# Limiting how many edge-window gathers the GpSimd queue keeps in flight during the preparation phase

A Trainium2 kernel in raw Bass, reviewed for correctness before it was run.

## The reference

~~~python
import numpy as np
import jax
import jax.numpy as jnp
def _softmax(x, axis=-1):
    return jax.nn.softmax(x, axis=axis)
def _gelu(x):
    return jax.nn.gelu(x, approximate=True)
def _silu(x):
    return jax.nn.silu(x)
def _sigmoid(x):
    return jax.nn.sigmoid(x)
def _layernorm(x, axis=-1, eps=1e-05):
    m = jnp.mean(x, axis=axis, keepdims=True)
    v = jnp.var(x, axis=axis, keepdims=True)
    return (x - m) / jnp.sqrt(v + eps)
def _scatter_add(tgt, idx, src, axis=0):
    return tgt.at[idx].add(src)
def _segment_sum(src, seg, n):
    return jax.ops.segment_sum(src, seg, n)
kernel_name = 'mk_gnn_ffn_d1_gnn_r8_2c04f7'
def setup_inputs(seed: int=0):
    np.random.seed(seed)
    _w = jnp.asarray
    def _rec_inputs():
        import jax
        import jax.numpy as jnp
        _gk = jax.random.key(seed)
        x = -0.0002117 + 1 * jax.random.normal(jax.random.fold_in(_gk, 1), (6250, 256), jnp.float32)
        src = jax.random.randint(jax.random.fold_in(_gk, 2), (200000,), 0, 6250, jnp.int32)
        dst = jax.random.randint(jax.random.fold_in(_gk, 3), (200000,), 0, 6250, jnp.int32)
        _o = jnp.argsort(dst, stable=True)
        src = src[_o]
        dst = dst[_o]
        return (x, src, dst)
    x, src, dst = _rec_inputs()
    def _L0_gnn_setup():
        import jax, jax.numpy as jnp
        import numpy as np
        N_NODES = 12500
        N_EDGES = 200000
        HIDDEN = 256
        N_LAYERS = 2
        key = jax.random.key(seed)
        k = jax.random.split(key, 7)
        x = jax.random.normal(k[0], (N_NODES, HIDDEN), dtype=jnp.float32)
        edge_index = jax.random.randint(k[1], (2, N_EDGES), 0, N_NODES, dtype=jnp.int64)
        s = 1.0 / np.sqrt(HIDDEN)
        W = jax.random.uniform(k[2], (N_LAYERS, HIDDEN, HIDDEN), jnp.float32, -s, s)
        b = jax.random.uniform(k[3], (N_LAYERS, HIDDEN), jnp.float32, -s, s)
        resW = jax.random.uniform(k[4], (HIDDEN, HIDDEN), jnp.float32, -s, s)
        resb = jax.random.uniform(k[5], (HIDDEN,), jnp.float32, -s, s)
        return {'x': x, 'edge_index': edge_index, 'W': W, 'b': b, 'resW': resW, 'resb': resb}
    _L0_gnn_all = _L0_gnn_setup()
    _L0_gnn_in = {k: v for k, v in _L0_gnn_all.items() if k in ('W', 'b', 'resW', 'resb')}
    del _L0_gnn_all
    def _L0_ffn_setup():
        import jax, jax.numpy as jnp
        import numpy as np
        E, D, H, TOP_K = (6, 256, 256, 2)
        ROUTER_H = D // 2
        key = jax.random.key(seed)
        ks = jax.random.split(key, 12)
        s = 1.0 / np.sqrt(D)
        sh = 1.0 / np.sqrt(H)
        sr = 1.0 / np.sqrt(ROUTER_H)
        return {'features': jax.random.normal(ks[0], (8, 512, D), dtype=jnp.float32), 'router_w1': jax.random.uniform(ks[1], (D, ROUTER_H), jnp.float32, -s, s), 'router_b1': jnp.zeros((ROUTER_H,), jnp.float32), 'router_w2': jax.random.uniform(ks[2], (ROUTER_H, E), jnp.float32, -sr, sr), 'router_b2': jnp.zeros((E,), jnp.float32), 'expert_w1': jax.random.uniform(ks[3], (E, D, H), jnp.float32, -s, s), 'expert_b1': jnp.zeros((E, H), jnp.float32), 'expert_w2': jax.random.uniform(ks[4], (E, H, H), jnp.float32, -sh, sh), 'expert_b2': jnp.zeros((E, H), jnp.float32), 'expert_w3': jax.random.uniform(ks[5], (E, H, D), jnp.float32, -sh, sh), 'expert_b3': jnp.zeros((E, D), jnp.float32)}
    _L0_ffn_all = _L0_ffn_setup()
    _L0_ffn_in = {k: v for k, v in _L0_ffn_all.items() if k in ('router_w1', 'router_b1', 'router_w2', 'router_b2', 'expert_w1', 'expert_b1', 'expert_w2', 'expert_b2', 'expert_w3', 'expert_b3')}
    del _L0_ffn_all
    return {'x': x, 'src': src, 'dst': dst, 'L0_gnn_W': _L0_gnn_in['W'], 'L0_gnn_b': _L0_gnn_in['b'], 'L0_gnn_resW': _L0_gnn_in['resW'], 'L0_gnn_resb': _L0_gnn_in['resb'], 'L0_ffn_router_w1': _L0_ffn_in['router_w1'], 'L0_ffn_router_b1': _L0_ffn_in['router_b1'], 'L0_ffn_router_w2': _L0_ffn_in['router_w2'], 'L0_ffn_router_b2': _L0_ffn_in['router_b2'], 'L0_ffn_expert_w1': _L0_ffn_in['expert_w1'], 'L0_ffn_expert_b1': _L0_ffn_in['expert_b1'], 'L0_ffn_expert_w2': _L0_ffn_in['expert_w2'], 'L0_ffn_expert_b2': _L0_ffn_in['expert_b2'], 'L0_ffn_expert_w3': _L0_ffn_in['expert_w3'], 'L0_ffn_expert_b3': _L0_ffn_in['expert_b3']}
def reference(x, src, dst, L0_gnn_W, L0_gnn_b, L0_gnn_resW, L0_gnn_resb, L0_ffn_router_w1, L0_ffn_router_b1, L0_ffn_router_w2, L0_ffn_router_b2, L0_ffn_expert_w1, L0_ffn_expert_b1, L0_ffn_expert_w2, L0_ffn_expert_b2, L0_ffn_expert_w3, L0_ffn_expert_b3):
    import jax
    import jax.numpy as jnp
    def _L0_gnn_ref(x, edge_index, W, b, resW, resb):
        import jax, jax.numpy as jnp
        import numpy as np
        N_NODES = 12500
        N_EDGES = 200000
        HIDDEN = 256
        N_LAYERS = 2
        N = x.shape[0]
        loop = jnp.arange(N, dtype=edge_index.dtype)
        src = jnp.concatenate([edge_index[0], loop])
        dst = jnp.concatenate([edge_index[1], loop])
        ew = jnp.ones(src.shape[0], dtype=x.dtype)
        deg = jax.ops.segment_sum(ew, dst, num_segments=N)
        dis = jnp.where(deg > 0, jax.lax.rsqrt(jnp.where(deg > 0, deg, 1.0)), 0.0)
        norm = dis[src] * ew * dis[dst]
        for l in range(W.shape[0]):
            x_res = x
            h = x @ W[l]
            msg = norm[:, None] * h[src]
            agg = jax.ops.segment_sum(msg, dst, num_segments=N) + b[l]
            x = jax.nn.relu(agg + x_res @ resW + resb)
        return x
    def _L0_ffn_ref(features, router_w1, router_b1, router_w2, router_b2, expert_w1, expert_b1, expert_w2, expert_b2, expert_w3, expert_b3):
        import jax, jax.numpy as jnp
        import numpy as np
        E, D, H, TOP_K = (6, 256, 256, 2)
        ROUTER_H = D // 2
        rh = jax.nn.relu(features @ router_w1 + router_b1)
        expert_logits = jax.nn.softmax(rh @ router_w2 + router_b2, axis=-1)
        top_w, top_i = jax.lax.top_k(expert_logits, TOP_K)
        routing_weights = jax.nn.softmax(top_w, axis=-1)
        h1 = jax.nn.relu(jnp.einsum('bsd,edh->bseh', features, expert_w1) + expert_b1)
        h2 = jax.nn.relu(jnp.einsum('bseh,ehf->bsef', h1, expert_w2) + expert_b2)
        expert_out = jnp.einsum('bsef,efo->bseo', h2, expert_w3) + expert_b3
        sel = jnp.take_along_axis(expert_out, top_i[:, :, :, None], axis=2)
        combined = jnp.sum(sel * routing_weights[..., None], axis=2)
        return combined
    edge_index = jnp.stack([src, dst])
    x = x + _L0_gnn_ref(_layernorm(x, axis=-1), edge_index, L0_gnn_W, L0_gnn_b, L0_gnn_resW, L0_gnn_resb)
    x = x + _L0_ffn_ref(_layernorm(x, axis=-1)[None], L0_ffn_router_w1, L0_ffn_router_b1, L0_ffn_router_w2, L0_ffn_router_b2, L0_ffn_expert_w1, L0_ffn_expert_b1, L0_ffn_expert_w2, L0_ffn_expert_b2, L0_ffn_expert_w3, L0_ffn_expert_b3)[0]
    return x
_drawn_inputs = setup_inputs
def setup_inputs(seed=0):
    import zlib
    import numpy as np
    out = dict(_drawn_inputs(seed))
    spreads = {'L0_ffn_router_b1': (0.0, 0.1),
     'L0_ffn_router_b2': (0.0, 0.1),
     'L0_ffn_expert_b1': (0.0, 0.692),
     'L0_ffn_expert_b2': (0.0, 0.294),
     'L0_ffn_expert_b3': (0.0, 0.1)}
    factors = {}
    for name, (base, spread) in spreads.items():
        noise = np.random.default_rng([zlib.crc32(name.encode()), seed]).standard_normal(out[name].shape)
        drawn = base * np.exp(spread * noise) if base else spread * noise
        out[name] = jnp.asarray(drawn.astype(out[name].dtype))
    for name, factor in factors.items():
        out[name] = (out[name] * factor).astype(out[name].dtype)
    return out
~~~

## The kernel before

This version passed the check below.

Parts that the change does not touch are left out, as marked.

~~~python
from contextlib import ExitStack
import concourse.bass as bass
from concourse import mybir
P = 128
F32 = mybir.dt.float32
BF16 = mybir.dt.bfloat16
F16 = mybir.dt.float16
I32 = mybir.dt.int32
ALU = mybir.AluOpType
ACT = mybir.ActivationFunctionType
AX = mybir.AxisListType.X
EPS = 1e-5
FAR = 16384
LOW = 2048.0
OUTSIDE = float(1 << 20)
SCATTERS = 4
class Link:
    def __init__(self, engine, sem):
        self.engine, self.sem, self.count, self.trip = engine, sem, 0, None
    def loop(self, i, per):
        self.trip, self.per, self.start = i, per, self.count
    def end(self, trips):
# ... lines 23 to 169 left out
class Router:
    STEPS = 36
# ... lines 172 to 228 left out
    def fill_steps(self, dve):
        if self.k < self.STEPS:
            dve.sem_inc(self.step_done, self.STEPS - self.k)
    def make_ranks(self, dve):
        for e in range(self.experts):
# ... lines 234 to 302 left out
    def choices(self, dve, i, n, last):
# ... lines 304 to 311 left out
        if last:
            self.step(dve, nc.vector.tensor_scalar(self.pick[:, :, 0:n, :], self.pick[:, :, 0:n, :], self.real[:, 0:1], None, ALU.mult))
        dve.sem_inc(self.picks_ready, 1)
        nc.vector.tensor_tensor(top[:, 4, 0:n], top[:, 2, 0:n], top[:, 1, 0:n], ALU.subtract).then_inc(self.gap_ready, 1)
    def gap_exp(self, act, i, n):
# ... lines 317 to 351 left out
    def scatter(self, pool, i, b, n):
        pool.wait_ge(self.placed, i + 1)
        pool.sem_inc(self.passed, 1)
        rows, dim = self.rows, self.dim
        for o in range(n):
# ... lines 357 to 365 left out
def gnn_moe_kernel(nc, x, src, dst, gnn_w, gnn_b, res_w, res_b, router_w1, router_b1, router_w2, router_b2,
# ... lines 367 to 375 left out
    HEAD = 8
    HIST = 28
# ... lines 378 to 382 left out
    ROWS = 2 * P
    NB = (nodes + experts * (ROWS - 1)) // ROWS
# ... lines 385 to 387 left out
    EARLY = pairs - 4
    EARLY_BLOCKS = -(-((EARLY + 1) * 2 * P - experts * (ROWS - 1)) // ROWS)
    W_COLS = 3 * K2 * dim + 2 * K2 + dim
# ... lines 391 to 396 left out
    with ctx:
        scopes = [ctx]
        def sb(name, shape, dt):
            return scopes[-1].enter_context(nc.sbuf_tensor(name, shape, dt))
# ... lines 401 to 404 left out
        def psum(name):
            return ctx.enter_context(nc.psum_tensor(name, [P, 512], F32))
        def sem(name):
            return ctx.enter_context(nc.semaphore(name))
        shuffled_sems = []
        def own_sem(name):
            shuffled_sems.append(nc.alloc_semaphore(name=name))
# ... lines 412 to 442 left out
        res_table = [nc.dram_tensor(f"res_table{l}", (padded, dim), F32).ap() for l in range(layers)]
        parts_table = nc.dram_tensor("parts_table", (P, tiles, 2 * dim), F16).ap()
        x2_table = nc.dram_tensor("x2_table", (padded, dim), F32).ap()
        first_rows = nc.dram_tensor("first_rows", (table_rows, 4 + dim), F32).ap()
        second_rows = nc.dram_tensor("second_rows", (table_rows, dim + 2), F32).ap()
        first_out = nc.dram_tensor("first_out", (nodes, dim), F32).ap()
        expert_pack = nc.dram_tensor("expert_pack", (experts, P, W_COLS), F32).ap()
# ... lines 450 to 452 left out
        packed_edges = nc.dram_tensor("packed_edges", (P * cols,), I32).ap()
        counts_table = nc.dram_tensor("counts_table", (pairs, P, tiles * 2 * P), F16).ap()
# ... lines 455 to 484 left out
        onehot_hi = sb("onehot_hi", [P, 2, HIST // 2, tiles, 2], BF16)
        heads = sb("heads", [P, 2 * pairs], F32)
        total = sb("total", [P, 2 * pairs], F32)
        zeros = sb("zeros", [P, 2 * pairs], F32)
        start = sb("start", [P, 2 * pairs], F32)
        start_i = sb("start_i", [P, 2 * pairs], I32)
        node = sb("node", [P, 2 * pairs], F32)
        node_base = sb("node_base", [P, 2 * pairs], F32)
        deg = sb("deg", [P, 2 * pairs], F32)
        over = sb("over", [P, 2 * pairs], F32)
        BATCH = 10
        batches = 2 * pairs // BATCH
        edge_hi = sb("edge_hi", [P, BATCH, slots], I32)
        node_keys = sb("node_keys", [P, 2, 2, BATCH, slots], F32)
        rest = sb("rest", [P, 2, dim], F32)
        message_scale = sb("message_scale", [P, tiles], F32)
        root_room = sb("root_room", [P, 1], F32)
        bias_squares = sb("bias_squares", [P, dim], F32)
        norm = sb("norm", [P, 4], F32)
        bound = sb("bound", [P, layers], F32)
        power = sb("power", [P, 2, layers], I32)
        half_exp = sb("half_exp", [P, layers], I32)
        assert 2 * pairs % BATCH == 0 and BATCH % 2 == 0
        windows = onehot_lo[:, :, :, :, :].rearrange("p b s v j -> p (b s v j)").bitcast(I32)[:, 0:2 * pairs * slots].rearrange("p (t s) -> p t s", s=slots)
        inside = key_i[:, 0:BATCH * slots].bitcast(F32).rearrange("p (t s) -> p t s", s=slots)
        edge_lo = key_i[:, BATCH * slots:2 * BATCH * slots].rearrange("p (t s) -> p t s", s=slots)
        res_rows = parts[:, :, :].rearrange("p t d -> p (t d)").bitcast(F32).rearrange("p (t d) -> p t d", d=dim)
        SQUARES_AT = tiles - 2 * layers * K2
        w_squares = res_rows[:, SQUARES_AT:tiles, :].rearrange("p t d -> p (t d)").rearrange("p (l k d) -> p l k d", l=layers, k=K2)
        LOADS = ((0, 8), (8, 18), (18, 30), (30, tiles))
        GROUPS = ((0, 4), (4, 8), (8, 12), (12, 18), (18, 24), (24, 30), (30, 36), (36, 42), (42, tiles))
        assert len(GROUPS) == 9
        STORES = tiles // 7
        full = (tiles - 1) * P
        def group_of(t):
            return next(g for g, (a, b) in enumerate(GROUPS) if a <= t < b)
        def load_of(t):
            return next(n for n, (a, b) in enumerate(LOADS) if a <= t < b)
        x_loaded = [sem(f"x_loaded{n}") for n in range(len(LOADS))]
        dst_loaded = sem("dst_loaded")
        src_loaded = sem("src_loaded")
        res_w_loaded = sem("res_w_loaded")
        gnn_w_loaded = sem("gnn_w_loaded")
        first_w_loaded = sem("first_w_loaded")
        FIRST_W = 16 * (4 + 6 * experts)
        cleared = sem("cleared")
        consts_made = sem("consts_made")
        pool_link = sem("pool_link")
        prep_link = sem("prep_link")
        onehots_ready = sem("onehots_ready")
        hist_used = sem("hist_used")
        packed_ready = sem("packed_ready")
        packed_stored = sem("packed_stored")
        heads_ready = sem("heads_ready")
        ones_summed = sem("ones_summed")
        starts_ready = sem("starts_ready")
        fetched = [sem(f"fetched{n}") for n in range(batches)]
        stats_made = sem("first_stats_made")
        centred = sem("centred")
        turned_ready = sem("turned_ready")
        turned_out = sem("turned_out")
        products_ready = sem("products_ready")
        res_ready = sem("res_ready")
        res_stored = [sem(f"first_res_stored{n}") for n in range(STORES)]
        keys_ready = sem("keys_ready")
        keys_turned = sem("keys_turned")
        keys_out = sem("keys_out")
        degrees_ready = sem("degrees_ready")
        roots_ready = sem("roots_ready")
        scales_ready = sem("scales_ready")
        squares_ready = sem("squares_ready")
        disorder_ready = sem("disorder_ready")
        message_ready = sem("first_message_ready")
        high_ready = sem("high_ready")
        rest_ready = sem("rest_ready")
        middle_ready = sem("middle_ready")
        HEAD_STEPS = head_cols // HIST
        HIST_BEFORE = (None, 1, 2, 3, 4, 5, 6)
        OFFSETS_BEFORE = 8
        NORMS_BEFORE = 15
        KEYS_FROM = (17, 25, 33, 41, 50)
        TURNED_BEHIND, ROOTS_BEHIND = 7, 8
        PARTS_BEHIND = 27
        ALL_STEPS = tiles + PARTS_BEHIND + 2
        def keys_at(step):
            return next((n * BATCH // 2 + step - a - TURNED_BEHIND for n, a in enumerate(KEYS_FROM) if 0 <= step - a - TURNED_BEHIND < BATCH // 2), None)
        def batch_of_roots(step):
            return next((n for n, a in enumerate(KEYS_FROM) if step == a + ROOTS_BEHIND), None)
        STEPS_OF_ROOTS = [("rows", g, a - 2) for g, (a, b) in enumerate(GROUPS)] + [("nodes", n, a + ROOTS_BEHIND + 0.5) for n, a in enumerate(KEYS_FROM)]
        ROOTS = [(of, n) for of, n, step in sorted(STEPS_OF_ROOTS, key=lambda r: r[2])]
        def product_bank(t):
            return bank[(0, 1, 6, 7)[t % 4]]
        def batch_tiles(n):
            return slice(n * BATCH, min((n + 1) * BATCH, tiles))
        with nc.Block() as block:
            @block.sync
            def _(sp):
                sp.wait_ge(cleared, 2)
                def load_edges(table, tile, s):
                    for a, b in ((0, 112), (112, P - 1)):
                        sp.dma_start(tile[a:b, 0:cols], table[a * cols:b * cols].rearrange("(p c) -> p c", c=cols)).then_inc(s, 16)
                    sp.dma_start(tile[P - 1:P, 0:last_cols], table[(P - 1) * cols:edges].rearrange("(p c) -> p c", p=1)).then_inc(s, 16)
                def load_rows(n):
                    a, b = LOADS[n]
                    whole = min(b, tiles - 1)
                    sp.dma_start(feat[:, a:whole, :], x[a * P:whole * P, :].rearrange("(t p) d -> p t d", p=P)).then_inc(x_loaded[n], 16)
                    if whole < b:
                        sp.dma_start(feat[0:last_rows, tiles - 1, :], x[full:nodes, :]).then_inc(x_loaded[n], 16)
                load_edges(dst, dst_sb, dst_loaded)
                load_rows(0)
                sp.dma_start(both_w[:, 0, :, dim:2 * dim], res_w.rearrange("(k p) d -> p k d", p=P)).then_inc(res_w_loaded, 16)
                sp.dma_start(both_w[:, 0, :, 0:dim], gnn_w[0].rearrange("(k p) d -> p k d", p=P)).then_inc(res_w_loaded, 16)
                sp.dma_start(bias_sum[:, :, :], gnn_b.partition_broadcast(P)).then_inc(res_w_loaded, 16)
                sp.dma_start(res_bias[:, :], res_b.partition_broadcast(P)).then_inc(res_w_loaded, 16)
                load_edges(src, src_sb, src_loaded)
                sp.dma_start(dst_sb[0:P - 1, cols:cols + 1], bass.AP(tensor=dst.tensor, offset=dst.offset + cols, ap=[[cols, P - 1], [1, 1]]), allow_slow_non_contiguous=True).then_inc(src_loaded, 16)
                sp.wait_ge(cleared, 3)
                for n in range(1, len(LOADS)):
                    load_rows(n)
                sp.dma_start(both_w[:, 1, :, 0:dim], gnn_w[1].rearrange("(k p) d -> p k d", p=P)).then_inc(gnn_w_loaded, 16)
                sp.dma_start(both_w[:, 1, :, dim:2 * dim], res_w.rearrange("(k p) d -> p k d", p=P)).then_inc(gnn_w_loaded, 16)
                sp.wait_ge(packed_ready, 1)
                sp.dma_start(packed_edges.rearrange("(p c) -> p c", c=cols), src_sb[:, :]).then_inc(packed_stored, 16)
                for n in range(STORES):
                    at = slice(n * 7, (n + 1) * 7)
                    sp.wait_ge(res_ready, at.stop)
                    sp.dma_start(rows_of(res_table[0], tiles)[:, at, :], res_rows[:, at, :]).then_inc(res_stored[n], 16)
                for n in range(STORES):
                    sp.wait_ge(res_stored[n], 16)
            @block.gpsimd
            def _(pool):
                link = Link(pool, pool_link)
                nc.gpsimd.iota(iota_lo[:, :, :], [[1, P], [0, 2]], 0, 0, allow_small_or_imprecise_dtypes=True).then_inc(consts_made, 1)
                link(nc.gpsimd.memset(ident[:, :], 0.0))
                link(nc.gpsimd.affine_select(out=ident[:, :], in_=ident[:, :], compare_op=ALU.not_equal, fill=1.0,
                                             base=0, pattern=[[-1, P]], channel_multiplier=1))
                link(nc.gpsimd.memset(upper[:, :], 1.0))
                link(nc.gpsimd.affine_select(out=upper[:, :], in_=upper[:, :], compare_op=ALU.is_gt, fill=0.0,
                                             base=0, pattern=[[1, P]], channel_multiplier=-1))
                nc.gpsimd.memset(ones[:, :], 1.0).then_inc(consts_made, 1)
                link(nc.gpsimd.iota(node[:, :], [[P, 2 * pairs]], 0, 1, allow_small_or_imprecise_dtypes=True))
                link(nc.gpsimd.tensor_scalar(node_base[:, :], node[:, :], float(P), None, ALU.mult))
                odd = node_base[:, :].rearrange("p (t o) -> p t o", o=2)[:, :, 1]
                nc.gpsimd.tensor_scalar(odd, odd, -float(tiles), None, ALU.add).then_inc(consts_made, 1)
                nc.gpsimd.iota(iota_hi[:, :, :], [[1, width], [0, 2]], 0, 0, allow_small_or_imprecise_dtypes=True)
                link(nc.gpsimd.tensor_copy(ident_h[:, :], ident[:, :]))
                link(nc.gpsimd.memset(real[:, :], 1.0))
                link(nc.gpsimd.affine_select(out=real[:, :], in_=real[:, :], compare_op=ALU.is_gt, fill=0.0,
                                             base=last_rows, pattern=[[0, 1]], channel_multiplier=-1))
                link(nc.gpsimd.memset(ones_b[:, :], 1.0))
                link(nc.gpsimd.tensor_copy(upper_b[:, :], upper[:, :]))
                link(nc.gpsimd.iota(region_base[:, :], [[region, experts]], 0, 0, allow_small_or_imprecise_dtypes=True))
                link(nc.gpsimd.tensor_copy(placed_to[:, 0, :], region_base[:, :]))
                link(nc.gpsimd.tensor_copy(placed_to[:, 1, :], region_base[:, :]))
                link(nc.gpsimd.iota(row_of[:, :], [[P, 2]], 0, 1, allow_small_or_imprecise_dtypes=True))
                link(nc.gpsimd.iota(tokens[:, :], [[P, 2]], 0, 1))
                for c in range(2):
                    link(nc.gpsimd.iota(block_of[:, c, :], [[1, NB]], 0 if c else -EARLY_BLOCKS, 0, allow_small_or_imprecise_dtypes=True))
                link(nc.gpsimd.tensor_scalar(far_rows[:, :], real[:, :], -OUTSIDE, OUTSIDE, ALU.mult, ALU.add))
                link(nc.gpsimd.memset(zero_rows[:, :, :], 0.0))
                pool.wait_ge(packed_stored, 16)
                pool.wait_ge(starts_ready, 1)
                pool.sem_inc(pool_link, 1)
                edge_list = packed_edges.rearrange("(a n) -> a n", a=1)
                for t in range(tiles):
                    pool.indirect_dma_start(windows[:, t, :], None, edge_list, bass.IndirectOffsetOnAxis(ap=start_i[:, t:t + 1], axis=1)).then_inc(fetched[t // BATCH], 16)
                pool.dma_start(router_w1_sb[:, :, :], router_w1.rearrange("(k p) d -> p k d", p=P)).then_inc(first_w_loaded, 16)
                pool.dma_start(router_w2_sb[:, :], router_w2).then_inc(first_w_loaded, 16)
                pool.dma_start(router_b1_sb[:, :], router_b1.rearrange("(p a) -> p a", a=1)).then_inc(first_w_loaded, 16)
                pool.dma_start(router_b2_sb[:, :], router_b2.partition_broadcast(P)).then_inc(first_w_loaded, 16)
                for e in range(experts):
                    for n, w in enumerate((expert_w1, expert_w2, expert_w3)):
                        pool.dma_start(expert_pack[e, :, n * K2 * dim:(n + 1) * K2 * dim].rearrange("p (k d) -> p k d", k=K2),
                                     w[e].rearrange("(k p) d -> p k d", p=P)).then_inc(first_w_loaded, 16)
                    for n, v in enumerate((expert_b1, expert_b2)):
                        pool.dma_start(expert_pack[e, :, 3 * K2 * dim + n * K2:3 * K2 * dim + (n + 1) * K2],
                                     v[e].rearrange("(k p) -> p k", p=P), allow_slow_non_contiguous=True).then_inc(first_w_loaded, 16)
                    pool.dma_start(expert_pack[e, :, 3 * K2 * dim + 2 * K2:], expert_b3[e].partition_broadcast(P)).then_inc(first_w_loaded, 16)
            @block.scalar
            def _(act):
                def centre(t):
                    act.wait_ge(stats_made, 2 * group_of(t) + 1)
                    nc.scalar.activation(feat[:, t, :], feat[:, t, :], ACT.Identity, bias=row_mean[:, t:t + 1]).then_inc(centred, 1)
                def deviations(g):
                    a, b = GROUPS[g]
                    act.wait_ge(stats_made, 2 * g + 2)
                    act.wait_ge(cleared, 4)
                    nc.scalar.activation(rstd[:, a:b], row_var[:, a:b], ACT.Sqrt, bias=eps_col[:, 0:1], scale=1.0 / dim).then_inc(roots_ready, 1)
                def turned_copy(t):
                    act.wait_ge(turned_ready, t + 1)
                    nc.scalar.activation(feat[:, t, :], bank[2 + t % 2][:, 0:K2 * P], ACT.Copy).then_inc(turned_out, 1)
                def keys_copy(i):
                    act.wait_ge(keys_turned, i + 1)
                    nc.scalar.activation(keys_t[:, i, :, :].rearrange("p k n -> p (k n)"), bank[4 + i % 2][:, 0:2 * P], ACT.Copy).then_inc(keys_out, 1)
                def roots(n):
                    act.wait_ge(degrees_ready, n + 1)
                    nc.scalar.activation(dis[:, batch_tiles(n)], deg[:, batch_tiles(n)], ACT.Sqrt, bias=1.0).then_inc(roots_ready, 1)
                def raw_message(t):
                    act.wait_ge(res_ready, t + 1)
                    nc.scalar.activation(feat[:, t, :], product_bank(t)[:, 0:dim], ACT.Copy).then_inc(message_ready, 1)
                def high(t):
                    act.wait_ge(message_ready, t + 1)
                    act.wait_ge(scales_ready, t // BATCH + 1)
                    if t % 7 == 0:
                        act.wait_ge(res_stored[t // 7], 16)
                    nc.scalar.activation(parts[:, t, 0:dim], feat[:, t, :], ACT.Copy, scale=message_scale[:, t:t + 1]).then_inc(high_ready, 1)
                def middle(t):
                    act.wait_ge(rest_ready, t + 1)
                    nc.scalar.activation(parts[:, t, dim:2 * dim], rest[:, t % 2, :], ACT.Copy, scale=LOW).then_inc(middle_ready, 1)
                act.wait_ge(cleared, 4)
                nc.scalar.activation(root_room[:, :], eps_col[:, 0:1], ACT.Sqrt)
                centre(0)
                centre(1)
                deviations(0)
                for t in range(ALL_STEPS):
                    if t + 2 < tiles:
                        centre(t + 2)
                        if group_of(t + 2) != group_of(t + 1):
                            deviations(group_of(t + 2))
                    if t < tiles:
                        turned_copy(t)
                    if 1 <= t <= tiles:
                        raw_message(t - 1)
                    if t == 8:
                        act.wait_ge(res_w_loaded, 16 * 4)
                        act.wait_ge(gnn_w_loaded, 16 * 2)
                        nc.scalar.activation(w_squares, both_w[:, :, :, :].rearrange("p l k d -> p (l k d)"), ACT.Square).then_inc(squares_ready, 1)
                    if keys_at(t - 3) is not None:
                        keys_copy(keys_at(t - 3))
                    if batch_of_roots(t) is not None:
                        roots(batch_of_roots(t))
                    if 0 <= t - PARTS_BEHIND < tiles:
                        high(t - PARTS_BEHIND)
                    if 0 <= t - PARTS_BEHIND - 2 < tiles:
                        middle(t - PARTS_BEHIND - 2)
            @block.tensor
            def _(pe):
                def count_heads(s):
                    pe.wait_ge(onehots_ready, s + 1)
                    for u in range(HIST):
                        mm = nc.tensor.matmul(bank[4][:, 0:tiles], onehot_lo[:, s % 2, u // 2, :, u % 2], onehot_hi[:, s % 2, u // 2, :, u % 2],
                                              start=s == 0 and u == 0, stop=s == HEAD_STEPS - 1 and u == HIST - 1)
                    mm.then_inc(hist_used, 1)
                def turn(t):
                    pe.wait_ge(centred, t + 1)
                    if t >= 2:
                        pe.wait_ge(turned_out, t - 1)
                    for k in range(K2):
                        tr = nc.tensor.transpose(bank[2 + t % 2][:, k * P:(k + 1) * P], feat[:, t, k * P:(k + 1) * P], ident[:, :])
                    tr.then_inc(turned_ready, 1)
                def products(t):
                    pe.wait_ge(turned_out, t + 1)
                    if t >= 4:
                        pe.wait_ge(message_ready, t - 3)
                    for k in range(K2):
                        mm = nc.tensor.matmul(product_bank(t)[:, :], feat[:, t, k * P:(k + 1) * P], both_w[:, 0, k, :], start=k == 0, stop=k == K2 - 1)
                    mm.then_inc(products_ready, 1)
                def turn_keys(i):
                    n, j = divmod(2 * i, BATCH)
                    b = bank[4 + i % 2]
                    pe.wait_ge(keys_ready, n + 1)
                    if i >= 2:
                        pe.wait_ge(keys_out, i - 1)
                    for k in range(2):
                        tr = nc.tensor.transpose(b[:, k * P:(k + 1) * P], node_keys[:, n % 2, k, j:j + 2, :].rearrange("p t s -> p (t s)"), ident[:, :])
                    tr.then_inc(keys_turned, 1)
                count_heads(0)
                pe.wait_ge(consts_made, 2)
                turn(0)
                turn(1)
                pe.wait_ge(res_w_loaded, 16 * 4)
                for t in range(tiles):
                    if t in HIST_BEFORE:
                        count_heads(HIST_BEFORE.index(t))
                    if t == OFFSETS_BEFORE:
                        pe.wait_ge(heads_ready, 1)
                        nc.tensor.matmul(bank[4][:, 0:2 * pairs], upper[:, :], heads[:, :], start=True, stop=True).then_inc(ones_summed, 1)
                        nc.tensor.matmul(bank[5][:, 0:2 * pairs], ones[:, :], heads[:, :], start=True, stop=True).then_inc(ones_summed, 1)
                    if t == NORMS_BEFORE:
                        pe.wait_ge(squares_ready, 1)
                        pe.wait_ge(starts_ready, 1)
                        for l in range(layers):
                            for k in range(K2):
                                mm = nc.tensor.matmul(bank[4 + l][:, :], ones[:, :], w_squares[:, l, k, :], start=k == 0, stop=k == K2 - 1)
                            mm.then_inc(ones_summed, 1)
                    products(t)
                    if t + 2 < tiles:
                        turn(t + 2)
                    if keys_at(t) is not None:
                        turn_keys(keys_at(t))
                for t in range(tiles, ALL_STEPS):
                    if keys_at(t) is not None:
                        turn_keys(keys_at(t))
                pe.wait_ge(disorder_ready, 1)
                pe.wait_ge(message_ready, tiles)
                nc.tensor.matmul(bank[6][:, 0:3], ones[:, :], disorder[:, :], start=True, stop=True).then_inc(ones_summed, 1)
            @block.vector
            def _(dve):
                link = Link(dve, prep_link)
                last_quarter = slice(P - 32, P)
                nc.vector.memset(dst_sb[last_quarter, :], (1 << 13) - 1).then_inc(cleared, 1)
                nc.vector.memset(src_sb[last_quarter, :], 0).then_inc(cleared, 1)
                nc.vector.memset(feat[:, tiles - 1, :], 0.0).then_inc(cleared, 1)
                nc.vector.memset(eps_col[:, :], EPS).then_inc(cleared, 1)
                nc.vector.memset(heads[:, tiles:], 0.0)
                nc.vector.memset(zeros[:, :], 0.0)
                link(nc.vector.memset(disorder[:, :], 0.0))
                def head_onehots(s):
                    at = slice(s * HIST, (s + 1) * HIST)
                    if s >= 2:
                        dve.wait_ge(hist_used, s - 1)
                    onehot_rows(onehot_lo[:, s % 2, :, :, :], head_lo[:, at], iota_lo, HIST, P)
                    onehot_rows(onehot_hi[:, s % 2, :, :, :], head_hi[:, at], iota_lo, HIST, tiles).then_inc(onehots_ready, 1)
                def stats(g):
                    a, b = GROUPS[g]
                    st, at = row_stats[:, a:b, :], slice(a, b)
                    dve.wait_ge(x_loaded[load_of(a)], 16 * (2 if load_of(a) == len(LOADS) - 1 else 1))
                    for t in range(a, b):
                        ins = nc.vector.bn_stats(row_stats[:, t, :], feat[:, t, :])
                    link(ins)
                    nc.vector.tensor_tensor(row_sum[:, at], st[:, :, 1], st[:, :, 4], ALU.add)
                    nc.vector.tensor_tensor(row_gap[:, at], st[:, :, 1], st[:, :, 4], ALU.subtract)
                    link(nc.vector.tensor_tensor(row_var[:, at], st[:, :, 2], st[:, :, 5], ALU.add))
                    nc.vector.tensor_scalar(row_mean[:, at], row_sum[:, at], -0.5, None, ALU.mult).then_inc(stats_made, 1)
                    link(nc.vector.tensor_tensor(row_gap[:, at], row_gap[:, at], row_gap[:, at], ALU.mult))
                    nc.vector.scalar_tensor_tensor(row_var[:, at], row_gap[:, at], dim / 4.0, row_var[:, at], ALU.mult, ALU.add).then_inc(stats_made, 1)
                def residual(t):
                    if t == GROUPS[group_of(t)][0]:
                        a, b = GROUPS[group_of(t)]
                        dve.wait_ge(roots_ready, ROOTS.index(("rows", group_of(t))) + 1)
                        link(nc.vector.reciprocal(rstd[:, a:b], rstd[:, a:b]))
# ... lines 816 to 824 left out
                def key_step(n, step):
                    ts = slice(n * BATCH, (n + 1) * BATCH)
                    def each_slot(v):
                        return v[:, ts].unsqueeze(2).to_broadcast([P, BATCH, slots])
                    if step == 0:
                        if n == 0:
                            dve.wait_ge(consts_made, 3)
                        dve.wait_ge(fetched[n], 16 * (min((n + 1) * BATCH, tiles) - n * BATCH))
                        nc.vector.tensor_scalar(edge_lo, windows[:, ts, :], P - 1, None, ALU.bitwise_and)
                        link(nc.vector.tensor_scalar(edge_hi[:, :, :], windows[:, ts, :], 7, None, ALU.logical_shift_right))
                    if step == 1:
                        if n >= 2:
                            dve.wait_ge(keys_turned, (n - 1) * BATCH // 2)
                        nc.vector.tensor_tensor(node_keys[:, n % 2, 0, :, :], edge_hi[:, :, :], each_slot(node_base), ALU.subtract)
                    if step == 2:
# ... lines 840 to 1035 left out
        def gather_sum(l):
# ... lines 1037 to 1039 left out
            scattered = own_sem(f"scattered{l}")
            passed = pool_link
            edges_back = own_sem(f"edges_back{l}")
            open_scope()
# ... lines 1044 to 1054 left out
            with nc.Block() as block:
                @block.gpsimd
                def _(pool):
# ... lines 1058 to 1065 left out
                    with pool.Fori(0, cols) as c:
                        pool.wait_ge(column_step, 9 * c + 3)
                        pool.wait_ge(scattered, 16 * c + 16)
                        pool.sem_inc(passed, 1)
                        pool.indirect_dma_start(gs_hs[:, :], None, hs_table[l], bass.IndirectOffsetOnAxis(ap=index[:, 0:1], axis=0)).then_inc(both_gathered, 16)
                        pool.indirect_dma_start(gs_agg[:, :], None, agg_table[l], bass.IndirectOffsetOnAxis(ap=index[:, 1:2], axis=0)).then_inc(both_gathered, 16)
                        pool.wait_ge(column_step, 9 * c + 9)
                        pool.sem_inc(passed, 1)
                        pool.indirect_dma_start(agg_table[l], bass.IndirectOffsetOnAxis(ap=index[:, 2:3], axis=0), gs_agg[:, :], None,
                                                bounds_check=padded - 1, oob_is_err=False).then_inc(scattered, 16)
# ... lines 1076 to 1113 left out
        QUAD = 4
        quads = P // QUAD
        UNITS = 2 * (tiles + 1)
        LAST_UNITS = tiles + 1
# ... lines 1118 to 1135 left out
        CHUNK = 7
        EARLY_CHUNKS = 4
# ... lines 1138 to 1153 left out
        ZEROS = 16 * 8
# ... lines 1155 to 1164 left out
        def count_and_sum(update):
# ... lines 1166 to 1170 left out
            STEP = 16
# ... lines 1172 to 1363 left out
        ROUTE_AT = (34, 42, 50, 86)
        EXPERTS_AT = (38, 46)
        LAST_PAIR = pairs - 1
# ... lines 1367 to 1549 left out
        def update_and_route(update, router, work):
# ... lines 1551 to 1554 left out
            with nc.Block() as block:
                @block.sync
                def _(sp):
                    def pair(i, j, b, last):
                        for o in range(1 if last else 2):
                            T = i * 2 + o
# ... lines 1561 to 1569 left out
                def _(dve):
                    def pair(i, j, b, last):
# ... lines 1572 to 1574 left out
                        for o in range(n):
                            dve.wait_ge(agg_back[o], i * 16 + 16)
                            dve.sem_inc(update.sums_out, 1)
                            update.add_res(dve, i * 2 + o, o, i)
                            update.add_x(dve, i, j, b, o)
# ... lines 1580 to 1629 left out
        def expert_blocks(router, counts):
            BLOCKS = 2 * NB
            WB, SB = 3, 6
# ... lines 1633 to 1696 left out
            class Work:
# ... lines 1698 to 1823 left out
                def early_list(self, dve):
# ... lines 1825 to 1838 left out
                    link(nc.vector.tensor_copy(block_table[:, 1, 0:n], block_row[:, 0:n]))
                    dve.sem_inc(list_ready, 1)
                    link(nc.vector.tensor_tensor(t, full, to, ALU.subtract))
                    link(nc.vector.tensor_scalar(t, t, float(n), None, ALU.add))
                    link(nc.vector.scalar_tensor_tensor(t, t, 0.0, full, ALU.max, ALU.min))
                def final_list(self, dve):
# ... lines 1845 to 1872 left out
                    link(nc.vector.tensor_copy(block_table[:, 1, n:], block_row[:, n:]))
                    dve.sem_inc(list_ready, 1)
                    link(nc.vector.tensor_tensor(more_held[:, :, 0:lean], placed_to[:, :, 1:experts], placed_to[:, :, 0:lean], ALU.subtract))
                    link(nc.vector.tensor_scalar(more_held[:, :, lean:experts], placed_to[:, :, lean:experts], -1.0, None, ALU.mult))
# ... lines 1877 to 1945 left out
                def gather(self, pool, b, k):
                    pool.wait_ge(index_ready, b + 1)
                    pool.sem_inc(passed, 1)
                    for h in range(2):
                        pool.indirect_dma_start(rows[:, k % SB, h, X2], None, first_out, bass.IndirectOffsetOnAxis(ap=to_token[:, k % SB, h:h + 1], axis=0),
                                                bounds_check=nodes - 1, oob_is_err=False).then_inc(first_back[k % 3], 16)
                def scatter(self, pool, b, k, table):
                    pool.wait_ge(result_ready, b + 1)
                    pool.sem_inc(passed, 1)
                    for h, cols_of in half:
                        pool.indirect_dma_start(table, bass.IndirectOffsetOnAxis(ap=to_token[:, k % SB, h:h + 1], axis=0), result[:, k % 2, cols_of], None,
# ... lines 1957 to 2016 left out
        def update_from_table(update):
# ... lines 2018 to 2026 left out
            with nc.Block() as block:
# ... lines 2028 to 2036 left out
                def _(dve):
                    def tile(T, u, o, last):
                        dve.wait_ge(agg_back[o], u * 16 + 16)
                        dve.sem_inc(update.sums_out, 1)
                        update.add_res(dve, T, o, u)
                        update.res_and_message(dve, T, o, u)
# ... lines 2043 to 2097 left out
_INS = ['x', 'src', 'dst', 'L0_gnn_W', 'L0_gnn_b', 'L0_gnn_resW', 'L0_gnn_resb', 'L0_ffn_router_w1', 'L0_ffn_router_b1',
        'L0_ffn_router_w2', 'L0_ffn_router_b2', 'L0_ffn_expert_w1', 'L0_ffn_expert_b1', 'L0_ffn_expert_w2', 'L0_ffn_expert_b2',
        'L0_ffn_expert_w3', 'L0_ffn_expert_b3']
def kernel(**inputs):
# ... lines 2102 to 2107 left out
    for name in _INS:
        a = _np.ascontiguousarray(inputs[name])
        arrays[f"in_{name}_dram"] = a
        args.append(nc.dram_tensor(f"in_{name}_dram", a.shape, _mybir.dt.from_np(a.dtype), kind="ExternalInput").ap())
    shape = inputs['x'].shape
    args.append(nc.dram_tensor("out_dram", shape, _mybir.dt.float32, kind="ExternalOutput").ap())
# ... lines 2114 to 2117 left out
~~~

## The change

The preparation phase fetches one window of packed edges per tile with an indirect DMA from the GpSimd queue, and all of these were issued back to back. The change paces that loop so that about three gathers are outstanding: before it issues gather t, the queue waits for gather t-3 on the batch's existing `fetched` semaphore. A `sem_inc` on `pool_link` follows the wait, in the style of the other guarded indirect DMAs. The consumers and their waits stay as they are.

~~~diff
--- before.py
+++ after.py
@@ -646,8 +646,11 @@
                 pool.wait_ge(starts_ready, 1)
                 pool.sem_inc(pool_link, 1)
                 edge_list = packed_edges.rearrange("(a n) -> a n", a=1)
                 for t in range(tiles):
+                    if t >= 3:
+                        pool.wait_ge(fetched[(t - 3) // BATCH], 16 * ((t - 3) % BATCH + 1))
+                        pool.sem_inc(pool_link, 1)
                     pool.indirect_dma_start(windows[:, t, :], None, edge_list, bass.IndirectOffsetOnAxis(ap=start_i[:, t:t + 1], axis=1)).then_inc(fetched[t // BATCH], 16)
                 pool.dma_start(router_w1_sb[:, :, :], router_w1.rearrange("(k p) d -> p k d", p=P)).then_inc(first_w_loaded, 16)
                 pool.dma_start(router_w2_sb[:, :], router_w2).then_inc(first_w_loaded, 16)
                 pool.dma_start(router_b1_sb[:, :], router_b1.rearrange("(p a) -> p a", a=1)).then_inc(first_w_loaded, 16)
~~~

## The check

The check is the build for the chip, then a run in the instruction-level simulator with its race detector on. The run must end, and the outputs must be finite and agree with the reference within bounds. The ways it can end:

A. it passes
B. a data race: two accesses to the same memory (SBUF, PSUM or DRAM) that nothing orders, a PSUM bank conflict among them
C. a semaphore race: a wait that different increments can meet, or an increment or clear that is not ordered with a wait and can change what the wait sees
D. deadlock or hang: instructions wait on each other for ever, whether the build finds the cycle, the simulator stops, or the run times out
E. NaN or inf turns up in an output or on the way
F. wrong values: finite, but they differ from the reference by more than the check allows
G. a read of memory that was never written or still holds another tile's data, or an access out of bounds
H. the build refuses the kernel: no space, an operand or instruction that the hardware rules do not allow, or a check of the builder such as low-precision accumulation
I. the chip stops the program with an error

## The review, before the run

Sizes. With 6250 nodes and P = 128, `tiles` is 49, `2 * pairs` is 50, `BATCH` is 10 and there are five `fetched` semaphores. Batches 0 to 3 hold ten gathers each, and batch 4 holds nine (tiles 40 to 48).

**Data path.** Gather t writes `windows[:, t, :]`, a slice of its own, and reads `edge_list` and `start_i[:, t:t + 1]`. The guards `pool.wait_ge(packed_stored, 16)` and `pool.wait_ge(starts_ready, 1)` still come before the loop. The reader is `key_step`, which waits for `16 * (min((n + 1) * BATCH, tiles) - n * BATCH)`. That is 160 for batches 0 to 3 and 144 for batch 4, the full count each time. No slot is reused inside the loop, so the new waits protect no data. Values, shapes and initialisation do not change.

**Deadlock.** Gather t-3 is always issued before the wait for it, and its completion does not depend on a later Pool instruction. The largest value demanded of a semaphore is 160 on batches 0 to 3 and 96 on batch 4 (t = 48, index 45), all reachable. The router and expert-pack loads behind the loop start later, but nothing shown makes the gathers depend on them.

**`pool_link`.** It gains 46 increments, all from Pool after its last `link(...)` wait in this block. The old code already made one uncounted `sem_inc` there, and `gather_sum` reuses the semaphore as `passed` with far more increments. Waits on it in omitted code cannot be excluded, but the pattern is established.

**`fetched` as a progress counter.** This deserves the least trust. The new wait is `pool.wait_ge(fetched[(t - 3) // BATCH], 16 * ((t - 3) % BATCH + 1))`, while the gathers use `.then_inc(fetched[t // BATCH], 16)`. Ten gathers therefore share one semaphore, and the wait is on a partial count.

At t = 3, gathers 0, 1 and 2 are all outstanding and all add 16 to `fetched[0]`. The wait for 16 is meant to show that gather 0 finished. Gather 1 or gather 2 can supply that 16, and so can a mix of their per-engine +1 updates.

At t = 4 the wait is for 32 with gathers 0 to 3 issued, and any two of the four can satisfy it. The previous wait proved no particular gather complete, so the ambiguity carries on.

Only a wait for a whole batch is unambiguous. At t = 12 the target is 160 on `fetched[0]`, which needs all ten gathers. Of the 46 new waits, four are of this kind (t = 12, 22, 32, 42). In the other 42, later gathers on the same semaphore are already in flight.

Issuing from one queue does not close this. The Trainium skill's page "DMA: Bandwidth & Descriptors" says that a transfer's share on each engine finishes independently, that completion is not FIFO per issuing engine, and that two in-flight DMAs sharing a semaphore can satisfy a wait intended for the first. It asks for one semaphore per in-flight slot.

Part of the visible code follows that rule. `x_loaded` and `res_stored` are lists with one semaphore per group, `first_back[k % 3]` rotates, and `scattered` has one transfer in flight per wait. The old `fetched` use was legal because its only shown reader took full batch counts.

The numerical result would survive, because DVE still waits for whole batches. A detector that checks which increments can meet a wait should still object at the first such wait. The change passes only if the detector treats one GpSimd queue's completions as ordered.

**Build.** There is no new memory, operand form or semaphore. The inserted instructions are of kinds already used here.

Chances: A 14%, B 2%, C 79%, D 2%, E 0.5%, F 0.5%, G 0.5%, H 1%, I 0.5%.

Forecast: C

## The result

The version failed with a semaphore race.

~~~text
SemaphoreRace: Pool (I-156) waits for semaphore $120 fetched0 >= 16, which can be met by Pool (I-148) (incremented it to 16) and also by Pool (I-154) (incremented it to 48): on hardware the wait may pass after either.
~~~

## The repair

A later version passed the same check. Against the failing version:

~~~diff
--- before.py
+++ after.py
@@ -641,20 +641,20 @@
                 for c in range(2):
                     link(nc.gpsimd.iota(block_of[:, c, :], [[1, NB]], 0 if c else -EARLY_BLOCKS, 0, allow_small_or_imprecise_dtypes=True))
                 link(nc.gpsimd.tensor_scalar(far_rows[:, :], real[:, :], -OUTSIDE, OUTSIDE, ALU.mult, ALU.add))
                 link(nc.gpsimd.memset(zero_rows[:, :, :], 0.0))
                 pool.wait_ge(packed_stored, 16)
                 pool.wait_ge(starts_ready, 1)
                 pool.sem_inc(pool_link, 1)
                 edge_list = packed_edges.rearrange("(a n) -> a n", a=1)
                 for t in range(tiles):
-                    if t >= 3:
-                        pool.wait_ge(fetched[(t - 3) // BATCH], 16 * ((t - 3) % BATCH + 1))
+                    if t % 5 == 0 and t > 0:
+                        pool.wait_ge(fetched[(t - 1) // BATCH], 16 * ((t - 1) % BATCH + 1))
                         pool.sem_inc(pool_link, 1)
                     pool.indirect_dma_start(windows[:, t, :], None, edge_list, bass.IndirectOffsetOnAxis(ap=start_i[:, t:t + 1], axis=1)).then_inc(fetched[t // BATCH], 16)
                 pool.dma_start(router_w1_sb[:, :, :], router_w1.rearrange("(k p) d -> p k d", p=P)).then_inc(first_w_loaded, 16)
                 pool.dma_start(router_w2_sb[:, :], router_w2).then_inc(first_w_loaded, 16)
                 pool.dma_start(router_b1_sb[:, :], router_b1.rearrange("(p a) -> p a", a=1)).then_inc(first_w_loaded, 16)
                 pool.dma_start(router_b2_sb[:, :], router_b2.partition_broadcast(P)).then_inc(first_w_loaded, 16)
                 for e in range(experts):
                     for n, w in enumerate((expert_w1, expert_w2, expert_w3)):
                         pool.dma_start(expert_pack[e, :, n * K2 * dim:(n + 1) * K2 * dim].rearrange("p (k d) -> p k d", k=K2),
~~~

## Why

The fault is the new wait in the gather loop:

`pool.wait_ge(fetched[(t - 3) // BATCH], 16 * ((t - 3) % BATCH + 1))`

Every gather in a batch adds 16 to one semaphore through `.then_inc(fetched[t // BATCH], 16)`. `BATCH` is 10, so ten gathers share `fetched[0]`. The wait treats a partial count as the completion of one particular gather. That holds only if no later gather on the same semaphore has been issued yet without being held back until the earlier ones had completed, and here later ones have.

The message can be tied to a trip by arithmetic. A target of 16 on `fetched[0]` requires `t - 3 = 0`, so the reported wait belongs to t = 3. By then trips 0, 1 and 2 have each issued a gather and nothing in the loop has waited for any of them. Their increments bring the semaphore to 16, 32 and 48 in whatever order they finish.

The tool names the instruction that brought it to 16 and the one that brought it to 48. Those are the first and the last of the three to count in the simulated run. Nothing orders the two, so either could be the increment that satisfies `>= 16`.

The fault is not limited to that trip. At t = 4 the wait is for 32 while gathers worth 64 have been issued. By the loop's arithmetic 42 of the 46 waits are ambiguous in this way. Only t = 12, 22, 32 and 42 ask for 160, the whole of a batch. The run reported the first case only, so the other 41 are a count from the code and not a tool result.

The version before the change passed because its shown reader, `key_step`, waits for the whole batch: 160, or 144 for the last one.

The repair replaces both the condition and the target:

`if t % 5 == 0 and t > 0:`
`pool.wait_ge(fetched[(t - 1) // BATCH], 16 * ((t - 1) % BATCH + 1))`

The wait now covers gather t-1, the last one issued. At t = 5 the target is 80, and gathers 0 to 4 have issued exactly 80. At t = 10 it is 160 on `fetched[0]`, with ten gathers issued. At t = 15 it is 80 on `fetched[1]`, with gathers 10 to 14 issued. The last wait, t = 45, asks for 80 on `fetched[4]`, with gathers 40 to 44 issued.

Each target equals everything issued on that semaphore so far, so every outstanding increment is needed and no other can stand in. Because 5 divides `BATCH`, no group of five straddles two semaphores. This cures the ambiguity and does not merely hide it.

The target is the essential part. The condition sets how often the queue drains: up to five gathers are in flight, and the count falls to zero at each of nine waits. That is a different pacing from a sliding window of three.

The line `pool.sem_inc(pool_link, 1)` has nothing to do with the fault. The passing version keeps it, though it now runs 9 times and not 46.

A true sliding window could use one semaphore per in-flight slot, with `key_step` waiting on those as well (not run). The evidence does not settle whether any limit on these gathers was needed, or what either pacing costs in time.

## On a chip

The values would most likely survive: each gather writes its own `windows[:, t, :]` slice and `key_step` waits for full batch counts, so only the claim that gather t-3 is finished breaks. The ambiguity itself is real on hardware, since the Trainium skill's page "DMA: Bandwidth & Descriptors" says early engine completions of a later DMA can fill the count meant for an earlier one. That the harm stops at pacing rests on the shown code; no chip run is shown.

## The review in hindsight

The review was right, on the step that worked out t = 3: gathers 0, 1 and 2 are all outstanding on `fetched[0]`, and "Gather 1 or gather 2 can supply that 16". The tool reported that same wait and target.

Two further steps held up. It refused to let one issuing queue count as ordering. It also separated the partial targets from the full-batch targets at t = 12, 22, 32 and 42. The repair draws the line at everything issued so far, so its waits for 80, half a batch, are unambiguous too.

It kept 14% for a pass in case the detector treated one queue's completions as ordered. The result shows that it does not for these indirect DMAs. Its sentence "Only a wait for a whole batch is unambiguous" holds for the 46 waits of this change but not in general, as the repair's waits for 80 show.

## What to carry to other kernels

When a change adds a wait on a DMA semaphore that several transfers share, compare the target with the total already issued on that semaphore at that point. If more has been issued than the target, and the later transfers were not held back until the earlier ones had completed, the wait does not show which of the outstanding transfers finished, even when all of them come from one queue. Either wait for the full issued total, as the repair does, or give each in-flight slot its own semaphore, as the Trainium skill's page "DMA: Bandwidth & Descriptors" asks. A semaphore that was safe for a whole-batch reader is not thereby safe as a progress counter.
